# A change to a kernel

A Trainium2 kernel in raw Bass. Each change is traced through the code before it is run; then its result is given, and at the end why.

## The inputs

From the reference program:

~~~python
kernel_name = 'mk_hybrid_d1_jaxref_r8_3cb341'
~~~

The reference program's inputs, by name, type and shape:

~~~text
L0_attn_a_x: float32 [2, 1024, 128]
L0_attn_a_W_q: float32 [1024, 128]
L0_attn_a_W_k: float32 [1024, 128]
L0_attn_a_W_v: float32 [1024, 128]
L0_attn_a_W_o: float32 [128, 1024]
L0_attn_b_W_Iq: float32 [128, 128]
L0_attn_b_W_Ik: float32 [128, 128]
L0_attn_b_W_Iw: float32 [4, 128]
L0_attn_b_gate_bias: float32 [4]
L0_attn_b_head_importance_bias: float32 [16]
L0_attn_b_W_q: float32 [128, 128]
L0_attn_b_W_k: float32 [128, 128]
L0_attn_b_W_v: float32 [128, 128]
L0_attn_b_W_gv: float32 [128, 128]
L0_attn_b_W_go: float32 [128, 128]
L0_attn_b_W_o: float32 [128, 128]
L0_ffn_router_w: float32 [8, 128]
L0_ffn_W1: float32 [8, 128, 512]
L0_ffn_b1: float32 [8, 512]
L0_ffn_W2: float32 [8, 512, 128]
L0_ffn_b2: float32 [8, 128]
~~~

## The kernel

This version passes the check below. Parts that the changes do not touch are left out, as marked.

~~~python
from contextlib import ExitStack
import concourse.bass as bass
import numpy as np
from concourse import mybir
F32 = mybir.dt.float32
BF16 = mybir.dt.bfloat16
I32 = mybir.dt.int32
ALU = mybir.AluOpType
ACT = mybir.ActivationFunctionType
AX_X = mybir.AxisListType.X
P = 128
BATCH, SEQ, D = 2, 1024, 128
TOKENS = BATCH * SEQ
TILES = TOKENS // P
QT = SEQ // P
GROUPS = TILES // 4
# ... lines 17 to 19 left out
HEADS, HD = 16, 8
IDX_HEADS, D_IDX = 4, 32
HPI = HEADS // IDX_HEADS
# ... lines 23 to 25 left out
PAIRS = BATCH * IDX_HEADS
SPLITS = 6
Q_PART = [0, 1, 2, 0, 1, 0]
K_PART = [0, 0, 0, 1, 1, 2]
M_ROWS = 2
STACK = M_ROWS + SPLITS * HD
VW = HD + 1
MASKED = -1.0e30
TAKEN = -3.0e38
FUTURE = -2.0e38
FLOOR = -1.0e38
# ... lines 37 to 42 stand in the diff
EREST = CAP - EROWS
ORDER = [0, 2, 4, 6, 7, 5, 3, 1]
UNITS = [(hi, qt) for hi in range(IDX_HEADS) for qt in ORDER]
# ... lines 46 to 63 left out
EGROUPS = [(0, 512 * g, [P] * 4) for g in range(4)] + [
    (e, TOKENS + (e - 1) * CAP, [P, P, EREST]) for e in range(1, EXPERTS)]
EGROUPS = EGROUPS[4:] + EGROUPS[:4]
ETILE = []
_n = 0
for _g in EGROUPS:
# ... lines 70 to 75 stand in the diff
        self.index, self.engine, self.nth, self.count = {}, [], [], {"act": 0, "dve": 0}
    def add(self, key, engine):
        self.index[key] = len(self.engine)
        self.engine.append(engine)
        self.count[engine] += 1
        self.nth.append(self.count[engine])
    def fill(self, pe, key):
        n = self.index[key]
        if n >= 8:
            pe.wait_ge(self.freed[self.engine[n - 8]], self.nth[n - 8])
        return n % 8
    def read(self, engine, key):
        n = self.index[key]
        engine.wait_ge(self.ready, n + 1)
        return n % 8
def hybrid_block(nc, x, Wq_a, Wk_a, Wv_a, Wo_a, W_Iq, W_Ik, gate_bias, W_q, W_k, W_v, W_gv, W_go, W_o,
                 router_w, W1, b1, W2, b2, rope_cos, rope_sin, out):
    with ExitStack() as ctx:
        def sb(name, shape, dt=F32):
            return ctx.enter_context(nc.sbuf_tensor(name, shape, dt))
        def sem(name):
            return ctx.enter_context(nc.semaphore(name))
        def dram(name, shape, dt=F32):
            return nc.dram_tensor(name, shape, dt, kind="Internal").ap()
        PS = ctx.enter_context(nc.psum_tensor("PS", [P, 8, 512], F32))
        ident = sb("ident", [P, P])
# ... lines 102 to 108 stand in the diff
        X = sb("X", [P, TILES, D])
        XN = sb("XN", [P, TILES, D])
        XNT = sb("XNT", [P, TOKENS])
        stats = sb("stats", [P, TILES, 6])
        meanvar = sb("meanvar", [P, TILES, 2])
        std = sb("std", [P, TILES])
        rstd = sb("rstd", [P, TILES])
        eps = sb("eps", [P, 1])
        big = sb("big", [P, 3, 2048])
        wbT = sb("wbT", [P, 8, P])
        wswT = sb("wswT", [P, 2, P])
        rw = sb("rw", [EXPERTS, P])
        rwT = sb("rwT", [P, EXPERTS])
        b1r = sb("b1r", [EXPERTS * FC, P])
        b1T = sb("b1T", [P, EXPERTS * FC])
        b2r = sb("b2r", [1, EXPERTS * D])
        gbr = sb("gbr", [1, PAIRS])
        neg_gb = sb("neg_gb", [P, PAIRS])
# ... lines 127 to 130 left out
        arena = sb("arena", [P, 15360])
        wa = [arena[:, 1024 * i:1024 * (i + 1)].rearrange("p (c d) -> p c d", d=P) for i in range(4)]
        wb = arena[:, 4096:5120].rearrange("p (c d) -> p c d", d=P)
        wo_t = arena[:, 5120:6144].rearrange("p (c d) -> p c d", d=P)
        XG = arena[:, 0:GTILES * D].rearrange("p (j d) -> p j d", d=D)
# ... lines 136 to 142 stand in the diff
        BIAS = [arena[:, 7168 + 512 * i:7168 + 512 * (i + 1)].bitcast(BF16) for i in range(4)]
        KS = [arena[:, 9216 + 1024 * i:9216 + 1024 * (i + 1)].bitcast(BF16)
              .rearrange("p (a n) -> p a n", a=2) for i in range(2)]
        QSw = [arena[:, 11264 + 2048 * i:11264 + 2048 * (i + 1)] for i in range(2)]
        QS = [v.bitcast(BF16).rearrange("p (a b n) -> p a b n", a=2, b=2) for v in QSw]
# ... lines 148 to 152 left out
        VALL = sb("VALL", [P, PAIRS, QT, HPI, VW])
        OALL = XNT[:, :].rearrange("p (n t c) -> p n t c", n=PAIRS, t=QT)
        GO = big[:, 0, :].rearrange("p (t d) -> p t d", d=D)
# ... lines 156 to 164 stand in the diff
        mh = [sb(f"mh{i}", [P, 2, P], BF16) for i in range(2)]
        rden = sb("rden", [P, HPI])
        lg = sb("lg", [P, TILES, EXPERTS])
        r8a = sb("r8a", [P, TILES, EXPERTS])
        r8b = sb("r8b", [P, TILES, EXPERTS])
        ex = sb("ex", [P, TILES, EXPERTS])
# ... lines 171 to 177 stand in the diff
        pos = sb("pos", [P, TILES], I32)
        XS = dram("XS", [SLOTS, D])
# ... lines 180 to 183 left out
        wa_loaded = [sem(f"wa_loaded{i}") for i in range(4)]
        small_loaded = sem("small_loaded")
        experts_loaded = sem("experts_loaded")
        consts_set = sem("consts_set")
# ... lines 188 to 190 left out
        ps_ready = sem("ps_ready")
        act_freed, dve_freed = sem("act_freed"), sem("dve_freed")
        var_ready, std_ready, xn_ready, xnT_ready = sem("var_ready"), sem("std_ready"), sem("xn_ready"), sem("xnT_ready")
        dve_step = sem("dve_step")
        prepared = sem("prepared")
# ... lines 196 to 208 stand in the diff
        staged_qkv = [sem(f"staged_qkv{s}") for s in range(2)]
        ld_ready, expk_ready, nexp_ready, key_ready, top_step, bias_ready = (
            sem("ld_ready"), sem("expk_ready"), sem("nexp_ready"), sem("key_ready"), sem("top_step"), sem("bias_ready"))
        mx_ready, mx_read, mh_ready, mt_ready, mrow_ready = (
            sem("mx_ready"), sem("mx_read"), sem("mh_ready"), sem("mt_ready"), sem("mrow_ready"))
        key_step, bias_step, mx_step = sem("key_step"), sem("bias_step"), sem("mx_step")
        st_ready, prob_ready, pv_step, ot_ready, ft_ready, fin_step, o_ready = (
            sem("st_ready"), sem("prob_ready"), sem("pv_step"), sem("ot_ready"), sem("ft_ready"), sem("fin_step"), sem("o_ready"))
        o_stored = sem("o_stored")
        LOOP_SEMS = [ld_ready, expk_ready, nexp_ready, key_ready, top_step, bias_ready, mx_ready, mx_read, mh_ready,
                     mt_ready, mrow_ready, key_step, bias_step, mx_step, st_ready, prob_ready, pv_step, ot_ready, ft_ready,
                     fin_step, o_ready, o_stored]
# ... lines 221 to 227 stand in the diff
            for g in range(GROUPS):
                bk.add(("xT", k, g), "act")
# ... lines 230 to 232 left out
        def plan_ffn(f):
            bk.add(("logits", f), "dve")
# ... lines 235 to 240 stand in the diff
                for c in range(FC):
                    bk.add(("h", f, g, c), "act" if c % 2 else "dve")
# ... lines 243 to 246 left out
        for b in range(BATCH):
            bk.add(("G", b), "act")
            for i in range(4):
# ... lines 250 to 267 stand in the diff
        plan_residual(1)
        plan_xt(4)
        plan_ffn(1)
# ... lines 271 to 311 stand in the diff
            sp.dma_start(b1r[:, :], b1.rearrange("e (c p) -> (e c) p", p=P)).then_inc(small_loaded, 16)
            sp.dma_start(b2r[:, :], b2.rearrange("(a e) d -> a (e d)", a=1)).then_inc(small_loaded, 16)
# ... lines 314 to 322 stand in the diff
            whole = SLOTS // P
            sp.dma_start(XS[0:whole * P, :].rearrange("(p j) d -> p (j d)", p=P),
                         arena[:, 8192:8192 + whole * D]).then_inc(slots_zeroed, 16)
            sp.dma_start(XS[whole * P:SLOTS, :], arena[0:SLOTS - whole * P, 8192:8192 + D]).then_inc(slots_zeroed, 16)
# ... lines 327 to 345 left out
            sp.dma_start(rcos, rope_cos).then_inc(rope_loaded, 16)
            sp.dma_start(rsin, rope_sin).then_inc(rope_loaded, 16)
            for o in range(2):
                sp.wait_ge(idx_ready, GROUPS * (o + 1))
# ... lines 350 to 378 stand in the diff
                                 ).then_inc(o_stored, 16)
                sp.wait_ge(o_stored, 16 * IDX_HEADS)
                sp.wait_ge(iter_done, 4 * it + 4)
                sp.sem_inc(iter_seen, 1)
# ... lines 383 to 395 left out
        def _(pool):
            steps = [0]
            def step(ins):
                steps[0] += 1
                ins.then_inc(pool_step, 1)
# ... lines 401 to 406 stand in the diff
                           allow_small_or_imprecise_dtypes=True))
            for e in range(EXPERTS):
                step(pool.memset(pow16[:, e:e + 1], float(16 ** e)))
                step(pool.memset(slot_base[:, e:e + 1], float(TOKENS + (e - 1) * CAP if e else 0)))
# ... lines 411 to 418 stand in the diff
                step(pool.tensor_copy(ident4_b[:, h, :], ident[:, :]))
            settle()
            pool.sem_inc(consts_set, 1)
            pool.memset(arena[:, 8192:8192 + SLOTS // P * D], 0.0).then_inc(arena_zeroed, 1)
# ... lines 423 to 426 left out
            pool.sem_inc(consts_set, 1)
# ... lines 428 to 435 stand in the diff
                pool.wait_ge(scattered, 16 * TILES * (f + 1))
# ... lines 437 to 445 left out
            for s in range(2):
                step(pool.memset(KS[s][0:M_ROWS, :, :], 1.0))
# ... lines 448 to 453 stand in the diff
                    w = P * (qt + 1)
# ... lines 455 to 461 left out
                    pool.affine_select(out=kv[:, w - P:w], in_=kv[:, w - P:w], pattern=[[-1, P]], compare_op=ALU.is_ge,
                                       fill=FUTURE, base=0, channel_multiplier=1).then_inc(key_step, 1)
# ... lines 464 to 487 left out
                pool.sem_inc(iter_done, 1)
                pool.wait_ge(iter_go, it + 1)
                pool.sem_inc(iter_seen, 1)
# ... lines 491 to 518 stand in the diff
            for j, name in enumerate(("AT", "C")):
# ... lines 520 to 537 stand in the diff
                for i in range(4):
                    k = bk.read(act, ("U", b, i))
                    if b == 1 and i == 0:
                        act.wait_ge(ps_ready, bk.index[("M", 0)] + 1)
# ... lines 542 to 547 stand in the diff
                if f == 0:
# ... lines 549 to 552 left out
                for g, (e, s0, rows) in enumerate(EGROUPS):
                    n = sum(rows)
                    for c in range(1, FC, 2):
# ... lines 556 to 558 left out
                        act.activation(H[g % 2][:, c, 0:n], PS[:, k, 0:n], ACT.Relu,
                                       bias=b1T[:, FC * e + c:FC * e + c + 1]).then_inc(act_freed, 1)
# ... lines 561 to 565 left out
                    if rows[-1] < P:
                        act.copy(XG[0:rows[-1], j + full, :], y[0:rows[-1], full, :]).then_inc(h_ready, 1)
                    h_count[0] += 1 + (rows[-1] < P)
                    act.wait_ge(h_ready, h_count[0])
# ... lines 570 to 575 stand in the diff
            for o in range(2):
                for c in range(GROUPS):
                    k = bk.read(act, ("idx", o, c))
# ... lines 579 to 591 stand in the diff
                    hi, qt = UNITS[j]
# ... lines 593 to 639 left out
                act.wait_ge(ft_ready, NU)
# ... lines 641 to 647 stand in the diff
        def _(pe):
# ... lines 649 to 664 stand in the diff
                for a in range(4):
                    ins = pe.transpose(PS[:, k, P * a:P * a + P], wa[3][:, 4 * i + a, :], ident[:, :])
                ins.then_inc(ps_ready, 1)
# ... lines 668 to 715 left out
            def ffn(f, k_ln):
# ... lines 717 to 725 left out
                for g in range(GROUPS):
                    k = bk.fill(pe, ("keyrow", f, g))
                    for a in range(4):
# ... lines 729 to 734 stand in the diff
                    e, s0, rows = EGROUPS[g]
# ... lines 736 to 741 left out
                for g, (e, s0, rows) in enumerate(EGROUPS):
# ... lines 743 to 752 left out
                    for a, r in enumerate(rows):
                        y = PS[0:r, k, D * a:D * a + D]
                        mm(y, ones[0:1, 0:r], b2r[:, D * e:D * e + D], True, False)
# ... lines 756 to 761 stand in the diff
            for o in range(2):
                for c in range(GROUPS):
# ... lines 764 to 777 stand in the diff
            mm(PS[:, 6, 0:P], mh[0][:, 0, :], mh[0][:, 1, :])
            with pe.Fori(0, BATCH) as it:
                def loads(hi):
                    return 2 * it + (hi // 2 + 1)
                def indexer(j):
                    hi, qt = UNITS[j]
# ... lines 784 to 884 left out
        def _(dve):
            steps = [0]
            def step(ins):
                steps[0] += 1
                ins.then_inc(dve_step, 1)
            def settle():
                dve.wait_ge(dve_step, steps[0])
            def do(ins):
                step(ins)
                settle()
# ... lines 895 to 915 left out
            def over_tiles(v):
                return v.unsqueeze(1).to_broadcast([P, TILES, EXPERTS])
            def over_experts(v):
                return v.unsqueeze(2).to_broadcast([P, TILES, EXPERTS])
            def pick(dst, table):
                do(dve.tensor_tensor(r8b[:, :, :], og[:, 0, :, :], table, ALU.mult))
                do(dve.tensor_reduce(dst, r8b[:, :, :], AX_X, ALU.add))
            def ffn(f):
# ... lines 924 to 938 left out
                dve.sem_inc(onehot_ready, 1)
                pick(pw, over_tiles(pow16[:, :]))
                do(dve.tensor_tensor(skey[:, :], prob, pw, ALU.mult))
                dve.sem_inc(skey_ready, 1)
# ... lines 943 to 967 stand in the diff
                for e in range(2, EXPERTS):
# ... lines 969 to 979 stand in the diff
                        n = sum(rows)
# ... lines 981 to 991 left out
                for g in range(GROUPS):
                    xs = X[:, 4 * g:4 * g + 4, :]
                    ins = dve.tensor_tensor(xs, xs, XN[:, 4 * g:4 * g + 4, :], ALU.add)
# ... lines 995 to 1003 left out
            dve.wait_ge(prepared, 9)
# ... lines 1005 to 1039 stand in the diff
                    kv = KEY[j % 3][:, 0:P * (qt + 1)]
                    if r == 0:
# ... lines 1042 to 1057 left out
                def max_parts(j, part):
                    hl = mh[j % 2][:, :, :].rearrange("p a (b c) -> p a b c", b=2)
                    nm = negm[:, :].rearrange("p (a b) -> p a b", a=2)
                    if part == 0:
                        dve.wait_ge(mx_read, MX_BASE[j + 1])
                        if P * (UNITS[j][1] + 1) > 512:
                            ins = dve.tensor_tensor(negm[:, :], mx[:, 0, :], mx[:, 1, :], ALU.min)
# ... lines 1065 to 1144 left out
~~~

## The check

Each version is built for the chip and then run in the instruction-level simulator with its race detector on. The run must end, and the outputs must be finite and agree with the reference within bounds. A version can fail by a data race, a semaphore race, a deadlock, NaN or inf, wrong values, a read of memory that it has not written, or a refusal by the build. The simulator fills memory that was never written with NaN and refuses most reads of bytes that still belong to an earlier tile.

## Change 1, to the kernel above

~~~diff
--- before.py
+++ after.py
@@ -37,6 +37,7 @@
 SINK_KEY = 3.0e38
 EXPERTS, FF = 8, 512
 FC = FF // P
+HALF = TILES // 2
 CAP = 320
 SLOTS = TOKENS + (EXPERTS - 1) * CAP
 EROWS = 2 * P
@@ -70,6 +71,7 @@
     ETILE.append(_n)
     _n += len(_g[2])
 GTILES = _n
+ROPES = [(o, c) for b in range(BATCH) for o in range(2) for c in (2 * b, 2 * b + 1)]
 class Banks:
     def __init__(self, ready, freed):
         self.ready, self.freed = ready, freed
@@ -102,7 +104,8 @@
         ident_b = sb("ident_b", [P, P], BF16)
         ident4_b = sb("ident4_b", [P, HPI, P], BF16)
         ones = sb("ones", [P, P])
-        earlier = sb("earlier", [P, P])
+        later = sb("later", [P, P])
+        ones_b = sb("ones_b", [P, 1], BF16)
         expert_m8 = sb("expert_m8", [P, EXPERTS])
         pow16 = sb("pow16", [P, EXPERTS])
         slot_base = sb("slot_base", [P, EXPERTS])
@@ -136,7 +139,8 @@
         XGT = [arena[:, 4736 + 512 * i:4736 + 512 * (i + 1)] for i in range(2)]
         H = [arena[:, 5760 + 2048 * i:5760 + 2048 * (i + 1)].rearrange("p (f n) -> p f n", f=FC) for i in range(2)]
         KR = arena[:, 9856:9856 + 2048]
-        junk = arena[:, 11904:11904 + 2048]
+        ABOVE = [arena[:, 11904 + 512 * i:11904 + 512 * (i + 1)].bitcast(BF16) for i in range(3)]
+        TIED = [arena[:, 13440 + 64 * i:13440 + 64 * (i + 1)].bitcast(BF16) for i in range(2)]
         EXPK = [arena[:, 1024 * i:1024 * (i + 1)] for i in range(2)]
         KEY = [arena[:, 2048 + 1024 * i:2048 + 1024 * (i + 1)] for i in range(3)]
         PROB = [arena[:, 5120 + 512 * i:5120 + 512 * (i + 1)] for i in range(4)]
@@ -156,9 +160,10 @@
         SG = [sb(f"SG{i}", [P, D]) for i in range(2)]
         rcos = arena[:, 0:1024]
         rsin = arena[:, 1024:2048]
-        rt = [arena[:, 2048 + 512 * i:2048 + 512 * (i + 1)] for i in range(4)]
+        rsum = [arena[:, 2048 + 512 * i:2048 + 512 * (i + 1)] for i in range(3)]
+        rtmp = arena[:, 3584:4096]
         parts = [arena[:, 4096 + 768 * i:4096 + 768 * (i + 1)].bitcast(BF16)
-                 .rearrange("p (a n) -> p a n", a=3) for i in range(2)]
+                 .rearrange("p (a n) -> p a n", a=3) for i in range(3)]
         top8 = sb("top8", [P, 8])
         mx = sb("mx", [P, 2, HPI])
         negm = sb("negm", [P, HPI])
@@ -171,7 +176,6 @@
         og = sb("og", [P, 2, TILES, EXPERTS])
         r1 = sb("r1", [P, 8, TILES])
         skey = sb("skey", [P, TILES])
-        acc = sb("acc", [P, TILES, 3])
         cs = sb("cs", [P, 2, EXPERTS])
         ovr = sb("ovr", [P, EXPERTS])
         ovp = sb("ovp", [P, EXPERTS])
@@ -196,13 +200,17 @@
         g_ready, u_ready, m_ready = sem("g_ready"), sem("u_ready"), sem("m_ready")
         logit_ready, exp_ready, onehot_ready, skey_ready, kr_ready, pos_ready = (
             sem("logit_ready"), sem("exp_ready"), sem("onehot_ready"), sem("skey_ready"), sem("kr_ready"), sem("pos_ready"))
+        above_ready, above_read = sem("above_ready"), sem("above_read")
+        tied_ready, tied_read = sem("tied_ready"), sem("tied_read")
         scattered = sem("scattered")
         group_loaded = [sem(f"group_loaded{g}") for g in range(len(EGROUPS))]
         xgT_ready, h_ready, y_ready, y_stored, gathered = (
             sem("xgT_ready"), sem("h_ready"), sem("y_ready"), sem("y_stored"), sem("gathered"))
         idx_ready, idx_stored = sem("idx_ready"), sem("idx_stored")
         rope_loaded, parts_ready = sem("rope_loaded"), sem("parts_ready")
-        parts_stored = [sem(f"parts_stored{i}") for i in range(2)]
+        parts_stored = [sem(f"parts_stored{i}") for i in range(len(ROPES))]
+        rsum_ready, part0_ready, rest_ready, part1_ready = (
+            sem("rsum_ready"), sem("part0_ready"), sem("rest_ready"), sem("part1_ready"))
         sg_ready, v_ready = sem("sg_ready"), sem("v_ready")
         zero_rows_set, stack_ready = sem("zero_rows_set"), sem("stack_ready")
         staged_idx = [sem(f"staged_idx{s}") for s in range(2)]
@@ -221,7 +229,7 @@
         iter_done, iter_seen, iter_go = sem("iter_done"), sem("iter_seen"), sem("iter_go")
         res_ready, out_stored = sem("res_ready"), sem("out_stored")
         bk = Banks(ps_ready, {"act": act_freed, "dve": dve_freed})
-        PREP = ["wbT0", "wbT1", "small", "woT0", "woT1"] + [f"AT{i}" for i in range(4)] + [f"C{i}" for i in range(4)]
+        PREP = ["woT0", "woT1"] + [f"AT{i}" for i in range(4)] + [f"C{i}" for i in range(4)]
         for k in PREP:
             bk.add(k, "act")
         def plan_xt(k):
@@ -235,6 +243,8 @@
             bk.add(("counts", f), "dve")
             for g in range(GROUPS):
                 bk.add(("keyrow", f, g), "act")
+            for half in range(2):
+                bk.add(("rank", f, half), "dve")
             n = len(EGROUPS)
             bk.add(("gx", f, 0), "dve")
             for g in range(n):
@@ -250,18 +260,20 @@
                 bk.add(("U", b, i), "act")
             bk.add(("M", b), "act")
         plan_residual(0)
+        for k in ("wbT0", "wbT1", "small"):
+            bk.add(k, "act")
         plan_xt(1)
         plan_ffn(0)
         plan_xt(2)
         for o in range(2):
             for c in range(GROUPS):
                 bk.add(("idx", o, c), "act")
-        for o in range(2):
-            for c in range(GROUPS):
-                bk.add(("rope", o, c), "dve")
-                bk.add(("ropesw", o, c), "dve")
-        for t in range(TILES):
-            bk.add(("vg", t), "dve")
+        for o, c in ROPES:
+            bk.add(("rope", o, c), "dve")
+            bk.add(("ropesw", o, c), "dve")
+            if (o, c) == ROPES[len(ROPES) // 2 - 1]:
+                for t in range(TILES):
+                    bk.add(("vg", t), "dve")
         LOOP_START = len(bk.engine)
         loop_free = {e: bk.count[e] for e in ("act", "dve")}
         plan_xt(3)
@@ -271,41 +283,33 @@
         Y_STORES = 16 * sum(1 + (rows[-1] < P) for _, _, rows in EGROUPS)
         LN_AT = {0: 0, 1: 1, 2: 2, 4: 3}
         block = ctx.enter_context(nc.Block())
-        def stage_pair(sp, s, n):
+        stacks = dram("stacks", [BATCH, 2, IDX_HEADS, 2, 2, HD, SPLITS, SEQ], BF16)
+        stacks_by_row = stacks.rearrange("b o n a c d s t -> b o (n a c d) s t")
+        stacks_by_head = stacks.rearrange("b o n a c d s t -> b o n c (d s) a t")
+        idx_by_pair = dram("idx_by_pair", [2, PAIRS, D_IDX, SEQ])
+        STACK_RUNS = [[(0, 3, 0), (3, 2, 0), (5, 1, 0)], [(0, 3, 0), (3, 2, 1), (5, 1, 2)]]
+        VALLf = VALL[:, :, :, :, :].rearrange("p n t h v -> p (n t h v)")
+        def stage_pair(sp, s, b, hi):
+            n = IDX_HEADS * b + hi
             for o, dst in ((0, IQ[s]), (1, IK[s])):
-                sp.dma_start(dst, idx_n[o, n]).then_inc(staged_idx[s], 16)
-            for i in range(SPLITS):
-                for par in range(2):
-                    r = 64 * par + M_ROWS + HD * i
-                    sp.dma_start(QS[s][r:r + HD, :, par, :], part_n[n, 0, Q_PART[i], par]).then_inc(staged_qkv[s], 16)
-                    sp.dma_start(KS[s][r:r + HD, :, :], part_n[n, 1, K_PART[i], par]).then_inc(staged_qkv[s], 16)
+                sp.dma_start(dst, idx_by_pair[o, bass.ds(n, 1)].rearrange("n d t -> (n d) t")).then_inc(staged_idx[s], 16)
             for par in range(2):
                 r = 64 * par
+                for o, dst in ((0, QS[s][:, :, par, :]), (1, KS[s])):
+                    src = stacks_by_head[bass.ds(b, 1), o, hi, par].rearrange("b r a t -> (b r) a t")
+                    sp.dma_start(dst[r + M_ROWS:r + STACK, :, :], src).then_inc(staged_qkv[s], 16)
                 sp.dma_start(QS[s][r:r + M_ROWS, :, par, :], QS[s][r:r + M_ROWS, :, 1 - par, :]).then_inc(staged_qkv[s], 16)
             nv = QT * HPI * VW
             sp.dma_start(VA[s][:, :], VALLf[:, bass.ds(nv * n, nv)]).then_inc(staged_qkv[s], 16)
-        IDX_DMAS, QKV_DMAS = 2, 4 * SPLITS + 2 + 1
-        VALLf = VALL[:, :, :, :, :].rearrange("p n t h v -> p (n t h v)")
-        class Parts:
-            def __getitem__(self, k):
-                n, o, part, par = k
-                if isinstance(n, int):
-                    return parts_by_pair[n, o, part, :, par].rearrange("a d t -> d a t")
-                return parts_by_pair[bass.ds(n, 1), o, part, :, par].rearrange("n a d t -> d (n a) t")
-        class Idx:
-            def __getitem__(self, k):
-                o, n = k
-                if isinstance(n, int):
-                    return idx_by_pair[o, n]
-                return idx_by_pair[o, bass.ds(n, 1)].rearrange("n d t -> (n d) t")
-        part_n, idx_n = Parts(), Idx()
-        parts_by_pair = dram("parts_by_pair", [PAIRS, 2, 3, 2, 2, HD, SEQ], BF16)
-        idx_by_pair = dram("idx_by_pair", [2, PAIRS, D_IDX, SEQ])
+        IDX_DMAS, QKV_DMAS = 2, 7
         @block.sync
         def _(sp):
             xt = x.rearrange("b (t p) d -> p (b t) d", p=P)
             sp.dma_start(X[:, 0:8, :], xt[:, 0:8, :]).then_inc(x_loaded, 16)
             sp.dma_start(X[:, 8:16, :], xt[:, 8:16, :]).then_inc(x_loaded, 16)
+            sp.dma_start(wa[3].rearrange("p c d -> p (c d)"), Wo_a).then_inc(wa_loaded[3], 16)
+            for i, w in enumerate((Wq_a, Wk_a, Wv_a)):
+                sp.dma_start(wa[i], w.rearrange("(c p) d -> p c d", p=P)).then_inc(wa_loaded[i], 16)
             for i, w in enumerate((W_Iq, W_Ik, W_q, W_k, W_v, W_gv, W_go, W_o)):
                 sp.dma_start(wb[:, i, :], w).then_inc(small_loaded, 16)
             sp.dma_start(rw[:, :], router_w).then_inc(small_loaded, 16)
@@ -314,9 +318,6 @@
             for b in range(BATCH):
                 sp.dma_start(gbr[:, b * IDX_HEADS:(b + 1) * IDX_HEADS],
                              gate_bias.rearrange("(a e) -> a e", a=1)).then_inc(small_loaded, 16)
-            sp.dma_start(wa[3].rearrange("p c d -> p (c d)"), Wo_a).then_inc(wa_loaded[3], 16)
-            for i, w in enumerate((Wq_a, Wk_a, Wv_a)):
-                sp.dma_start(wa[i], w.rearrange("(c p) d -> p c d", p=P)).then_inc(wa_loaded[i], 16)
             sp.dma_start(W1s[:, :, :], W1.rearrange("e p f -> p e f")).then_inc(experts_loaded, 16)
             sp.dma_start(W2s[:, :, :, :], W2.rearrange("e (c p) d -> p e c d", p=P)).then_inc(experts_loaded, 16)
             sp.wait_ge(arena_zeroed, 1)
@@ -350,29 +351,30 @@
                 for b in range(BATCH):
                     sp.dma_start(idx_by_pair[o, b * IDX_HEADS:(b + 1) * IDX_HEADS].rearrange("n d t -> (n d) t"),
                                  big[:, o, b * SEQ:(b + 1) * SEQ]).then_inc(idx_stored, 16)
-            for o in range(2):
-                for c in range(GROUPS):
-                    i = GROUPS * o + c
-                    b, t0 = c // 2, (c % 2) * 512
-                    sp.wait_ge(parts_ready, i + 1)
-                    for a in range(3):
-                        for hi in range(IDX_HEADS):
-                            sp.dma_start(parts_by_pair[b * IDX_HEADS + hi, o, a].rearrange("a b d t -> (a b d) t")
-                                         [:, t0:t0 + 512], parts[i % 2][32 * hi:32 * hi + 32, a, :]
-                                         ).then_inc(parts_stored[i % 2], 16)
-            for i in range(2):
-                sp.wait_ge(parts_stored[i], 16 * 12 * GROUPS)
-            sp.wait_ge(idx_stored, 16 * 4)
-            sp.wait_ge(v_ready, TILES)
-            sp.wait_ge(stack_ready, 1)
-            stage_pair(sp, 0, 0)
+            for i, (o, c) in enumerate(ROPES):
+                t0 = (c % 2) * 512
+                sp.wait_ge(parts_ready, i + 1)
+                for s0, n, part in STACK_RUNS[o]:
+                    src = parts[i % 3][:, part:part + n, :]
+                    if n > 1 and o == 1:
+                        src = parts[i % 3][:, part:part + 1, :].to_broadcast([P, n, 512])
+                    sp.dma_start(stacks_by_row[c // 2, o][:, s0:s0 + n, t0:t0 + 512], src).then_inc(parts_stored[i], 16)
+                if i == len(ROPES) // 2 - 1:
+                    sp.wait_ge(idx_stored, 16 * 4)
+                    sp.wait_ge(v_ready, TILES)
+                    sp.wait_ge(stack_ready, 1)
+                    for k in range(i + 1):
+                        sp.wait_ge(parts_stored[k], 16 * len(STACK_RUNS[0]))
+                    stage_pair(sp, 0, 0, 0)
+            for k in range(len(ROPES) // 2, len(ROPES)):
+                sp.wait_ge(parts_stored[k], 16 * len(STACK_RUNS[0]))
             def iteration(it, last):
                 n0 = IDX_HEADS * it
-                stage_pair(sp, 1, n0 + 1)
+                stage_pair(sp, 1, it, 1)
                 for hi in range(IDX_HEADS):
                     if hi < 2 or (hi == 2 and not last):
                         sp.wait_ge(pv_step, KB_BASE[QT * (hi + 1)] * HPI)
-                        stage_pair(sp, hi % 2, n0 + hi + 2)
+                        stage_pair(sp, hi % 2, it + (hi + 2) // IDX_HEADS, (hi + 2) % IDX_HEADS)
                 for hi in range(IDX_HEADS):
                     sp.wait_ge(o_ready, QT * (hi + 1))
                     sp.dma_start(XNT[:, bass.ds(256 * (n0 + hi), 256)], OST[hi][:, :, :].rearrange("p t c -> p (t c)")
@@ -401,6 +403,7 @@
             def settle():
                 pool.wait_ge(pool_step, steps[0])
             step(pool.memset(ones[:, :], 1.0))
+            step(pool.memset(ones_b[:, :], 1.0))
             step(pool.memset(ident[:, :], 0.0))
             step(pool.memset(eps[:, :], LN_EPS))
             step(pool.iota(expert_m8[:, :], [[1, EXPERTS]], base=-EXPERTS, channel_multiplier=0,
@@ -411,8 +414,8 @@
             settle()
             step(pool.affine_select(out=ident[:, :], in_=ident[:, :], pattern=[[-1, P]], compare_op=ALU.not_equal,
                                     fill=1.0, base=0, channel_multiplier=1))
-            step(pool.affine_select(out=earlier[:, :], in_=ones[:, :], pattern=[[-1, P]], compare_op=ALU.is_gt,
-                                    fill=0.0, base=0, channel_multiplier=1))
+            step(pool.affine_select(out=later[:, :], in_=ones[:, :], pattern=[[1, P]], compare_op=ALU.is_gt,
+                                    fill=0.0, base=0, channel_multiplier=-1))
             settle()
             step(pool.tensor_copy(ident_b[:, :], ident[:, :]))
             for h in range(HPI):
@@ -428,8 +431,9 @@
             def move_tokens(f):
                 if f == 0:
                     pool.wait_ge(slots_zeroed, 32)
-                pool.wait_ge(pos_ready, f + 1)
                 for t in range(TILES):
+                    if t % HALF == 0:
+                        pool.wait_ge(pos_ready, 2 * f + t // HALF + 1)
                     pool.indirect_dma_start(out=XS[:, :], out_offset=bass.IndirectOffsetOnAxis(ap=pos[:, t:t + 1], axis=0),
                                             in_=XN[:, t, :], in_offset=None).then_inc(scattered, 16)
                 pool.wait_ge(y_stored, Y_STORES * (f + 1))
@@ -448,6 +452,13 @@
                 step(pool.memset(KS[s][64:64 + M_ROWS, :, :], 1.0))
             settle()
             pool.sem_inc(stack_ready, 1)
+            for i in range(len(ROPES)):
+                pool.wait_ge(part1_ready, i + 1)
+                pool.tensor_tensor(parts[i % 3][:, 2, :], rsum[i % 3], parts[i % 3][:, 1, :], ALU.subtract
+                                   ).then_inc(parts_ready, 1)
+            pool.wait_ge(parts_ready, len(ROPES))
+            for i in range(len(ROPES) - 3, len(ROPES)):
+                pool.wait_ge(parts_stored[i], 48)
             with pool.Fori(0, BATCH) as it:
                 def key(j):
                     hi, qt = UNITS[j]
@@ -491,28 +502,12 @@
             move_tokens(1)
         @block.scalar
         def _(act):
-            def copy_out(key, dst, src, done, func=ACT.Copy, **kw):
-                act.activation(dst, src, func, **kw).then_inc(done, 1)
-            for i in range(2):
-                k = bk.read(act, f"wbT{i}")
-                src = PS[:, k, :].rearrange("p (a d) -> p a d", d=P)
-                act.copy(wbT[:, 4 * i:4 * i + 4, :], src).then_inc(prepared, 1)
-                if i == 0:
-                    for o in range(2):
-                        pr = src[:, 2 + o, :].rearrange("p (c r) -> p c r", r=2)
-                        dw = wswT[:, o, :].rearrange("p (c r) -> p c r", r=2)
-                        act.copy(dw[:, :, 0], pr[:, :, 1]).then_inc(prepared, 1)
-                        act.copy(dw[:, :, 1], pr[:, :, 0]).then_inc(prepared, 1)
-                    act.wait_ge(prepared, 5)
-                else:
-                    act.wait_ge(prepared, 6)
-                act.sem_inc(act_freed, 1)
-            k = bk.read(act, "small")
-            act.copy(rwT[:, :], PS[:, k, 0:EXPERTS]).then_inc(prepared, 1)
-            act.copy(b1T[:, :], PS[:, k, 64:64 + EXPERTS * FC]).then_inc(prepared, 1)
-            act.mul(neg_gb[:, :], PS[:, k, 128:128 + PAIRS], -1.0).then_inc(prepared, 1)
-            act.wait_ge(prepared, 9)
-            act.sem_inc(act_freed, 1)
+            def deviations(k):
+                act.wait_ge(var_ready, k + 1)
+                if k == 0:
+                    act.wait_ge(consts_set, 1)
+                act.activation(std[:, :], meanvar[:, :, 1], ACT.Sqrt, bias=eps[:, 0:1]).then_inc(std_ready, 1)
+            deviations(0)
             for i in range(2):
                 k = bk.read(act, f"woT{i}")
                 act.copy(wo_t[:, 4 * i:4 * i + 4, :], PS[:, k, :].rearrange("p (a d) -> p a d", d=P)).then_inc(act_freed, 1)
@@ -520,18 +515,15 @@
                 for i in range(4):
                     k = bk.read(act, f"{name}{i}")
                     act.copy(big[:, j, 512 * i:512 * i + 512], PS[:, k, :]).then_inc(act_freed, 1)
-            def transposed(k):
-                if k in (0, 1, 2, 4):
-                    act.wait_ge(var_ready, LN_AT[k] + 1)
-                    if k == 0:
-                        act.wait_ge(consts_set, 1)
-                    act.activation(std[:, :], meanvar[:, :, 1], ACT.Sqrt, bias=eps[:, 0:1]).then_inc(std_ready, 1)
+            def transposed(k, norm=True):
+                if norm:
+                    deviations(LN_AT[k])
                 if k == 3:
                     act.wait_ge(xn_ready, TILES * (k + 1))
                 for g in range(GROUPS):
                     b = bk.read(act, ("xT", k, g))
                     act.copy(XNT[:, 512 * g:512 * g + 512], PS[:, b, :]).then_inc(act_freed, 1)
-            transposed(0)
+            transposed(0, False)
             for b in range(BATCH):
                 k = bk.read(act, ("G", b))
                 act.copy(G[:, b, :], PS[:, k, 0:P]).then_inc(act_freed, 1)
@@ -542,6 +534,14 @@
                     act.copy(big[:, 2, 512 * i:512 * i + 512], PS[:, k, :]).then_inc(act_freed, 1)
                 k = bk.read(act, ("M", b))
                 act.mul(M[:, b, :], PS[:, k, 0:P], DK_A ** -0.5).then_inc(act_freed, 1)
+            def values_and_gates():
+                act.wait_ge(idx_stored, 64)
+                for t in range(TILES):
+                    k = bk.read(act, ("vg", t))
+                    act.activation(GO[:, t, :], PS[:, k, 256:384], ACT.Sigmoid).then_inc(sg_ready, 1)
+                    if t >= 2:
+                        act.wait_ge(v_ready, t - 1)
+                    act.activation(SG[t % 2][:, :], PS[:, k, 128:256], ACT.Sigmoid).then_inc(sg_ready, 1)
             def ffn(f):
                 act.wait_ge(logit_ready, f + 1)
                 act.activation(ex[:, :, :], r8a[:, :, :], ACT.Exp).then_inc(exp_ready, 1)
@@ -570,6 +570,26 @@
                     act.sem_inc(act_freed, 1)
                     act.sem_inc(y_ready, 1)
             h_count = [0]
+            for i in range(2):
+                k = bk.read(act, f"wbT{i}")
+                src = PS[:, k, :].rearrange("p (a d) -> p a d", d=P)
+                act.copy(wbT[:, 4 * i:4 * i + 4, :], src).then_inc(prepared, 1)
+                if i == 0:
+                    for o in range(2):
+                        pr = src[:, 2 + o, :].rearrange("p (c r) -> p c r", r=2)
+                        dw = wswT[:, o, :].rearrange("p (c r) -> p c r", r=2)
+                        act.copy(dw[:, :, 0], pr[:, :, 1]).then_inc(prepared, 1)
+                        act.copy(dw[:, :, 1], pr[:, :, 0]).then_inc(prepared, 1)
+                    act.wait_ge(prepared, 5)
+                else:
+                    act.wait_ge(prepared, 6)
+                act.sem_inc(act_freed, 1)
+            k = bk.read(act, "small")
+            act.copy(rwT[:, :], PS[:, k, 0:EXPERTS]).then_inc(prepared, 1)
+            act.copy(b1T[:, :], PS[:, k, 64:64 + EXPERTS * FC]).then_inc(prepared, 1)
+            act.mul(neg_gb[:, :], PS[:, k, 128:128 + PAIRS], -1.0).then_inc(prepared, 1)
+            act.wait_ge(prepared, 9)
+            act.sem_inc(act_freed, 1)
             transposed(1)
             ffn(0)
             transposed(2)
@@ -579,13 +599,17 @@
                     act.copy(big[:, o, 512 * c:512 * c + 512], PS[:, k, :]).then_inc(idx_ready, 1)
                     act.wait_ge(idx_ready, GROUPS * o + c + 1)
                     act.sem_inc(act_freed, 1)
-            act.wait_ge(idx_stored, 64)
-            for t in range(TILES):
-                k = bk.read(act, ("vg", t))
-                act.activation(GO[:, t, :], PS[:, k, 256:384], ACT.Sigmoid).then_inc(sg_ready, 1)
-                if t >= 2:
-                    act.wait_ge(v_ready, t - 1)
-                act.activation(SG[t % 2][:, :], PS[:, k, 128:256], ACT.Sigmoid).then_inc(sg_ready, 1)
+            for i in range(len(ROPES) + 1):
+                if i < len(ROPES):
+                    act.wait_ge(rsum_ready, i + 1)
+                    if i >= 3:
+                        act.wait_ge(parts_stored[i - 3], 16 * len(STACK_RUNS[0]))
+                    act.copy(parts[i % 3][:, 0, :], rsum[i % 3]).then_inc(part0_ready, 1)
+                if i >= 1:
+                    act.wait_ge(rest_ready, i)
+                    act.copy(parts[(i - 1) % 3][:, 1, :], rsum[(i - 1) % 3]).then_inc(part1_ready, 1)
+                if i == len(ROPES) // 2 - 1:
+                    values_and_gates()
             act.wait_ge(dve_freed, loop_free["dve"])
             with act.Fori(0, BATCH) as it:
                 def expk(j):
@@ -641,7 +665,7 @@
                 act.sem_inc(iter_done, 1)
                 act.wait_ge(iter_go, it + 1)
                 act.sem_inc(iter_seen, 1)
-            transposed(3)
+            transposed(3, False)
             transposed(4)
             ffn(1)
         @block.tensor
@@ -649,16 +673,6 @@
             def mm(out_, lhsT, rhs, start=True, stop=True):
                 return pe.matmul(out_, lhsT, rhs, start=start, stop=stop, skip_group_check=True)
             pe.wait_ge(consts_set, 1)
-            pe.wait_ge(small_loaded, 16 * 13)
-            for i in range(2):
-                k = bk.fill(pe, f"wbT{i}")
-                for a in range(4):
-                    ins = pe.transpose(PS[:, k, P * a:P * a + P], wb[:, 4 * i + a, :], ident[:, :])
-                ins.then_inc(ps_ready, 1)
-            k = bk.fill(pe, "small")
-            pe.transpose(PS[:, k, 0:EXPERTS], rw[:, :], ident[0:EXPERTS, 0:EXPERTS])
-            pe.transpose(PS[:, k, 64:64 + EXPERTS * FC], b1r[:, :], ident[0:EXPERTS * FC, 0:EXPERTS * FC])
-            mm(PS[:, k, 128:128 + PAIRS], ones[0:1, :], gbr[:, :]).then_inc(ps_ready, 1)
             pe.wait_ge(wa_loaded[3], 16)
             for i in range(2):
                 k = bk.fill(pe, f"woT{i}")
@@ -729,6 +743,23 @@
                         t = 4 * g + a
                         ins = pe.transpose(PS[:, k, P * a:P * a + P], skey[:, t:t + 1].to_broadcast([P, P]), ident[:, :])
                     ins.then_inc(ps_ready, 1)
+                for half in range(2):
+                    k = bk.fill(pe, ("rank", f, half))
+                    for j in range(TILES):
+                        n = (2 * f + half) * TILES + j
+                        pe.wait_ge(above_ready, n + 1)
+                        for t in range(HALF):
+                            ins = mm(PS[:, k, t:t + 1], ABOVE[n % 3][:, P * t:P * t + P], ones_b[:, :],
+                                     j == 0 and t == 0, j == TILES - 1)
+                        ins.then_inc(above_read, 1)
+                        if j // HALF == half:
+                            m = (2 * f + half) * HALF + j % HALF
+                            pe.wait_ge(tied_ready, m + 1)
+                            t = j % HALF
+                            mm(PS[:, k, t:t + 1], TIED[m % 2], ones_b[:, :], False, False).then_inc(tied_read, 1)
+                    pe.wait_ge(above_read, (2 * f + half + 1) * TILES)
+                    pe.wait_ge(tied_read, (2 * f + half + 1) * HALF)
+                    pe.sem_inc(ps_ready, 1)
                 if f == 0:
                     pe.wait_ge(experts_loaded, 32)
                 def gx(g):
@@ -756,6 +787,16 @@
                         for c in range(FC):
                             ins = mm(y, H[g % 2][:, c, P * a:P * a + r], W2s[:, e, c, :], False, c == FC - 1)
                     ins.then_inc(ps_ready, 1)
+            pe.wait_ge(small_loaded, 16 * 13)
+            for i in range(2):
+                k = bk.fill(pe, f"wbT{i}")
+                for a in range(4):
+                    ins = pe.transpose(PS[:, k, P * a:P * a + P], wb[:, 4 * i + a, :], ident[:, :])
+                ins.then_inc(ps_ready, 1)
+            k = bk.fill(pe, "small")
+            pe.transpose(PS[:, k, 0:EXPERTS], rw[:, :], ident[0:EXPERTS, 0:EXPERTS])
+            pe.transpose(PS[:, k, 64:64 + EXPERTS * FC], b1r[:, :], ident[0:EXPERTS * FC, 0:EXPERTS * FC])
+            mm(PS[:, k, 128:128 + PAIRS], ones[0:1, :], gbr[:, :]).then_inc(ps_ready, 1)
             transposes(1)
             ffn(0, 1)
             transposes(2)
@@ -764,14 +805,14 @@
                     after_act(("xT", 2, c))
                     k = bk.fill(pe, ("idx", o, c))
                     mm(PS[:, k, :], wbT[:, o, :], XNT[:, 512 * c:512 * c + 512]).then_inc(ps_ready, 1)
-            for o in range(2):
-                for c in range(GROUPS):
-                    for name, w in (("rope", wbT[:, 2 + o, :]), ("ropesw", wswT[:, o, :])):
-                        k = bk.fill(pe, (name, o, c))
-                        mm(PS[:, k, :], w, XNT[:, 512 * c:512 * c + 512]).then_inc(ps_ready, 1)
-            for t in range(TILES):
-                k = bk.fill(pe, ("vg", t))
-                mm(PS[:, k, 0:384], XNT[:, P * t:P * t + P], wbT[:, 4:7, :]).then_inc(ps_ready, 1)
+            for i, (o, c) in enumerate(ROPES):
+                for name, w in (("rope", wbT[:, 2 + o, :]), ("ropesw", wswT[:, o, :])):
+                    k = bk.fill(pe, (name, o, c))
+                    mm(PS[:, k, :], w, XNT[:, 512 * c:512 * c + 512]).then_inc(ps_ready, 1)
+                if i == len(ROPES) // 2 - 1:
+                    for t in range(TILES):
+                        k = bk.fill(pe, ("vg", t))
+                        mm(PS[:, k, 0:384], XNT[:, P * t:P * t + P], wbT[:, 4:7, :]).then_inc(ps_ready, 1)
             pe.wait_ge(act_freed, loop_free["act"])
             pe.wait_ge(dve_freed, loop_free["dve"])
             pe.wait_ge(stack_ready, 1)
@@ -943,25 +984,9 @@
                 k = bk.read(dve, ("counts", f))
                 dve.tensor_reduce(cs[:, :, :], PS[:, k, 0:2 * P].rearrange("p (a t e) -> p a e t", a=2, e=EXPERTS),
                                   AX_X, ALU.add).then_inc(dve_freed, 1)
-                do(dve.memset(acc[:, :, :], 0.0))
-                dve.wait_ge(act_freed, bk.nth[bk.index[("keyrow", f, GROUPS - 1)]])
-                for t in range(TILES):
-                    own = skey[:, t:t + 1]
-                    if t:
-                        step(dve.tensor_scalar(junk[:, 0:P * t], KR[:, 0:P * t], own, 0.0, ALU.is_ge, ALU.add,
-                                               accum_out=acc[:, t, 0:1]))
-                        settle()
-                    step(dve.tensor_scalar(junk[:, P * t:TOKENS], KR[:, P * t:TOKENS], own, 0.0, ALU.is_gt, ALU.add,
-                                           accum_out=acc[:, t, 1:2]))
-                    settle()
-                    step(dve.scalar_tensor_tensor(out=junk[:, P * t:P * t + P], in0=KR[:, P * t:P * t + P], scalar=own,
-                                                  in1=earlier[:, :], op0=ALU.is_equal, op1=ALU.mult,
-                                                  accum_out=acc[:, t, 2:3]))
-                    settle()
-                do(dve.tensor_reduce(rin, acc[:, :, :], AX_X, ALU.add))
-                pick(base, over_tiles(cs[:, 1, :]))
-                do(dve.tensor_tensor(rin, rin, base, ALU.subtract))
-                do(dve.tensor_scalar(dropped, rin, float(CAP), None, ALU.is_ge))
+                suffix, diff = pw, over
+                dve.wait_ge(dve_freed, bk.nth[bk.index[("counts", f)]])
+                pick(suffix, over_tiles(cs[:, 1, :]))
                 do(dve.tensor_scalar(ovr[:, :], cs[:, 0, :], -float(CAP), 0.0, ALU.add, ALU.max))
                 do(dve.memset(ovp[:, 0:1], 0.0))
                 do(dve.tensor_scalar(ovp[:, 1:2], cs[:, 0, 0:1], -float(CAP), None, ALU.add))
@@ -969,11 +994,38 @@
                     do(dve.tensor_tensor(ovp[:, e:e + 1], ovp[:, e - 1:e], ovr[:, e - 1:e], ALU.add))
                 pick(base, over_tiles(slot_base[:, :]))
                 pick(over, over_tiles(ovp[:, :]))
-                do(dve.tensor_tensor(over, over, base, ALU.subtract))
-                do(dve.tensor_tensor(over, over, dropped, ALU.mult))
-                do(dve.tensor_tensor(base, base, rin, ALU.add))
-                do(dve.tensor_tensor(base, base, over, ALU.add))
-                dve.tensor_copy(pos[:, :], base).then_inc(pos_ready, 1)
+                do(dve.tensor_tensor(diff, over, base, ALU.subtract))
+                for half in range(2):
+                    c0 = HALF * P * half
+                    for j in range(TILES):
+                        n = (2 * f + half) * TILES + j
+                        if n >= 3:
+                            dve.wait_ge(above_read, n - 2)
+                        if j < 2:
+                            dve.wait_ge(act_freed, bk.nth[bk.index[("keyrow", f, 2 * half + 1)]])
+                        own = skey[:, j:j + 1]
+                        cut = min(max(P * (j + 1) - c0, 0), HALF * P)
+                        if cut:
+                            ins = dve.tensor_scalar(ABOVE[n % 3][:, 0:cut], KR[:, c0:c0 + cut], own, None, ALU.is_lt)
+                        if cut < HALF * P:
+                            ins = dve.tensor_scalar(ABOVE[n % 3][:, cut:HALF * P], KR[:, c0 + cut:c0 + HALF * P], own,
+                                                    None, ALU.is_le)
+                        ins.then_inc(above_ready, 1)
+                        if j // HALF == half:
+                            m = (2 * f + half) * HALF + j % HALF
+                            if m >= 2:
+                                dve.wait_ge(tied_read, m - 1)
+                            dve.scalar_tensor_tensor(out=TIED[m % 2], in0=KR[:, P * j:P * j + P], scalar=own,
+                                                     in1=later[:, :], op0=ALU.is_equal, op1=ALU.mult
+                                                     ).then_inc(tied_ready, 1)
+                    k = bk.read(dve, ("rank", f, half))
+                    ts = slice(HALF * half, HALF * half + HALF)
+                    do(dve.tensor_tensor(rin[:, ts], PS[:, k, 0:HALF], suffix[:, ts], ALU.subtract))
+                    dve.sem_inc(dve_freed, 1)
+                    step(dve.scalar_tensor_tensor(out=dropped[:, ts], in0=rin[:, ts], scalar=float(CAP), in1=diff[:, ts],
+                                                  op0=ALU.is_ge, op1=ALU.mult))
+                    do(dve.tensor_tensor(base[:, ts], base[:, ts], rin[:, ts], ALU.add))
+                    dve.tensor_tensor(pos[:, ts], base[:, ts], dropped[:, ts], ALU.add).then_inc(pos_ready, 1)
                 for g in range(-1, len(EGROUPS)):
                     if g >= 0:
                         e, s0, rows = EGROUPS[g]
@@ -1005,35 +1057,41 @@
             ffn(0)
             layer_norm(2)
             dve.wait_ge(rope_loaded, 32)
-            for o in range(2):
-                for c in range(GROUPS):
-                    i = GROUPS * o + c
-                    cols = slice((c % 2) * 512, (c % 2) * 512 + 512)
-                    k = bk.read(dve, ("rope", o, c))
-                    dve.tensor_tensor(rt[0], PS[:, k, :], rcos[:, cols], ALU.mult).then_inc(dve_freed, 1)
-                    k = bk.read(dve, ("ropesw", o, c))
-                    dve.tensor_tensor(rt[1], PS[:, k, :], rsin[:, cols], ALU.mult).then_inc(dve_freed, 1)
-                    dve.wait_ge(dve_freed, bk.nth[bk.index[("ropesw", o, c)]])
-                    do(dve.tensor_tensor(rt[0], rt[0], rt[1], ALU.add))
-                    if i >= 2:
-                        dve.wait_ge(parts_stored[i % 2], 16 * 12 * (i // 2))
-                    pt = parts[i % 2]
-                    do(dve.tensor_copy(pt[:, 0, :], rt[0]))
-                    do(dve.tensor_tensor(rt[0], rt[0], pt[:, 0, :], ALU.subtract))
-                    do(dve.tensor_copy(pt[:, 1, :], rt[0]))
-                    dve.tensor_tensor(pt[:, 2, :], rt[0], pt[:, 1, :], ALU.subtract).then_inc(parts_ready, 1)
-                    dve.wait_ge(parts_ready, i + 1)
-            dve.wait_ge(consts_set, 2)
-            for t in range(TILES):
-                k = bk.read(dve, ("vg", t))
-                dve.wait_ge(sg_ready, 2 * t + 2)
-                b, kb = t // QT, t % QT
-                dve.tensor_tensor(VALL[:, b * IDX_HEADS:(b + 1) * IDX_HEADS, kb, :, 0:HD],
-                                  PS[:, k, 0:P].rearrange("p (n h d) -> p n h d", n=IDX_HEADS, h=HPI),
-                                  SG[t % 2][:, :].rearrange("p (n h d) -> p n h d", n=IDX_HEADS, h=HPI),
-                                  ALU.mult).then_inc(v_ready, 1)
-                dve.wait_ge(v_ready, t + 1)
-                dve.sem_inc(dve_freed, 1)
+            def rotate(i):
+                o, c = ROPES[i]
+                cols = slice((c % 2) * 512, (c % 2) * 512 + 512)
+                if i >= 3:
+                    dve.wait_ge(parts_ready, i - 2)
+                k = bk.read(dve, ("rope", o, c))
+                dve.tensor_tensor(rsum[i % 3], PS[:, k, :], rcos[:, cols], ALU.mult).then_inc(dve_freed, 1)
+                k = bk.read(dve, ("ropesw", o, c))
+                if i:
+                    dve.wait_ge(rsum_ready, i)
+                dve.tensor_tensor(rtmp, PS[:, k, :], rsin[:, cols], ALU.mult).then_inc(dve_freed, 1)
+                dve.wait_ge(dve_freed, bk.nth[bk.index[("ropesw", o, c)]])
+                dve.tensor_tensor(rsum[i % 3], rsum[i % 3], rtmp, ALU.add).then_inc(rsum_ready, 1)
+            def values_and_gates():
+                dve.wait_ge(consts_set, 2)
+                for t in range(TILES):
+                    k = bk.read(dve, ("vg", t))
+                    dve.wait_ge(sg_ready, 2 * t + 2)
+                    b, kb = t // QT, t % QT
+                    dve.tensor_tensor(VALL[:, b * IDX_HEADS:(b + 1) * IDX_HEADS, kb, :, 0:HD],
+                                      PS[:, k, 0:P].rearrange("p (n h d) -> p n h d", n=IDX_HEADS, h=HPI),
+                                      SG[t % 2][:, :].rearrange("p (n h d) -> p n h d", n=IDX_HEADS, h=HPI),
+                                      ALU.mult).then_inc(v_ready, 1)
+                    dve.wait_ge(v_ready, t + 1)
+                    dve.sem_inc(dve_freed, 1)
+            for i in range(len(ROPES) + 1):
+                if i < len(ROPES):
+                    rotate(i)
+                if i >= 1:
+                    dve.wait_ge(part0_ready, i)
+                    dve.wait_ge(rsum_ready, i)
+                    v = rsum[(i - 1) % 3]
+                    dve.tensor_tensor(v, v, parts[(i - 1) % 3][:, 0, :], ALU.subtract).then_inc(rest_ready, 1)
+                if i == len(ROPES) // 2 - 1:
+                    values_and_gates()
             with dve.Fori(0, BATCH) as it:
                 def top(j, r):
                     hi, qt = UNITS[j]
~~~

### Trace

1. Hunks in order.
 - Constants and `ROPES` are added.
 - SBUF: `later`, `ones_b` added; `junk` becomes `ABOVE` x3 (arena 11904..13440) and `TIED` x2 (13440..13568); `rsum` x3, `rtmp`; third `parts` (to 6400); `acc` dropped.
 - Semaphores: `above_*`, `tied_*`, eight `parts_stored`, four rope semaphores.
 - Bank plan: `wbT`/`small` move after residual 0; `rank` keys added; rope split around `vg`.
 - Sync: `stacks` DRAM layout, new `stage_pair`, load order, stores interleaved with staging.
 - Pool: constants, two-step `pos_ready`, third rope part.
 - Act: `deviations`, moved weight copies, rope copies.
 - PE: moved weight transposes, rank matmuls, rope order.
 - DVE: rank comparison, positions, `rotate`.

2. Spaces. Each `ABOVE` is 512 fp32 words = 1024 bf16 = `HALF * P`; each `TIED` is 64 words = 128 bf16. KR ends at 11904, so nothing overlaps. The zero source for XS spans 8192..12416 (SLOTS = 4288, whole = 33), which touches KR and ABOVE[0]. The old junk touched it too. DVE writes ABOVE only after `act_freed` reaches a keyrow copy; the act wait on slot zeroing would sit in left-out lines. KR itself lies in that source and is written by that same copy, so the ordering is unchanged.

3. Moved weight transposes. Small loads number 8+1+1+1+2 = 13, matching `16 * 13`. The plan is woT, AT, C, xT0, G/U/M, residual, wbT0, wbT1, small, xT1; PE and act follow it where printed. `prepared` reaches 1+4+1+3 = 9, and DVE waits for 9 directly before `ffn(0)`. wb (4096..5120) shares bytes with XGT[0] (4736..): can DVE overwrite it early? No: `prepared` 9 follows the PE reads. Whether a left-out PE line waits on `prepared` earlier cannot be seen. An xT1 `act_freed` value still implies the weight copies.

4. `deviations(0)` runs first on act and needs `var_ready` 1 and `consts_set`. PE's woT fills do not depend on it. Calls with norm are k = 0 (separately), 1, 2, 4, as before; k = 3 passes False.

5. Rank arithmetic. At tile j, partition p holds token 128j+p. For columns before `cut`, a token is counted if `KR < own`; later columns use `is_le`, so earlier ties count. Half 0: j=0 cut 128, j=7 cut 1024, j=15 cut 1024. Half 1: j=0 cut 0, j=8 cut 128, j=15 cut 1024. `later` keeps ones where c - p > 0, and TIED adds equal earlier tokens within the tile. This equals the old descending rank. bf16 zeros and ones are exact, and the sum is fp32.

6. Rank PSUM. Only j=0, t=0 has start; it clears the bank over all four quadrants. Do columns 1..7 then add stale data? The Trainium skill's PSUM page says a matmul without the first flag overwrites where the bit is clear, so their first writes overwrite. TIED always follows all eight ABOVE matmuls of its j. Output columns are distinct in one open group, so no second clear arises. Act and DVE use other banks until `ps_ready`.

7. Rank slots. n=3 waits `above_read` 2-1 = 1, so n=0 is read; n=31 waits 29, so n=28 is read. m=2 waits `tied_read` 1; m=15 waits 14. When cut is 128, two DVE writes share one increment on the second. Does it cover the first? The PSUM page gives VectorE a strict FIFO queue, and the VectorE page says the next op does not start until the pipe drains; it covers. PE waits for both read counts before `pe.sem_inc(ps_ready, 1)`, so the last TIED matmul (after above's final one) is covered. KR half 0 needs keyrows 0 and 1, half 1 needs 2 and 3: index `2 * half + 1` fits.

8. Positions. `suffix` uses `pw`, whose last printed read is the settled skey product. `diff = over - base`; dropped is `(rin >= CAP) * diff`; pos = base + rin + dropped, the old formula. The settle after base also counts the dropped step. Pool waits `2f+1` at t=0 and `2f+2` at t=8.

9. Stack layout. Row order n, a, c, d is 128 rows, matching old `32*hi + 16a + 8par + d`. Q runs give parts 0,1,2,0,1,0; K runs give 0,0,0,1,1,2. Rows are now (d s) rather than (s d), but for both Q and K, so the contraction is the same. The destination is 48 rows, 2..50 off r; source [48, 2, 1024]. Broadcast is only on a source, which the DMA page permits. Staging count: 2·(2+1)+1 = 7. `bass.ds` with plain ints was already used for VALLf.

10. Rope pipeline. `rotate(3)` waits `parts_ready` 1, so pool finished with rsum[0], and act before it. Act i=3 waits 48 on store 0 (three DMAs); act i=7 waits on store 4. The remainder waits `part0_ready`, act's second copy waits `rest_ready`, pool waits `part1_ready`. rtmp reuse waits the previous `rsum_ready`. No chain lacks an edge.

11. Hang around i=3? DVE has done `rotate(3)` and act has done part 0 of i=3, then both enter values; PE emits vg after rope 3. Sync has stored 0..2 and blocks on `parts_ready` 4, which comes after values from trip 4: rotate(4) needs only `parts_ready` 2, act needs store 1. Then sync sees `v_ready` 16, stages pair 0 and stores 4..7. Trip 8 closes remainder 7. It drains.

12. Loop entry. Pool KEY (2048..5120) covers rsum, rtmp and parts; pool waits all `parts_ready` and stores 5, 6, 7, the last user of each buffer, older ones being chained through act. EXPK over rcos/rsin waits `dve_freed`. PROB (5120..) overlaps parts[1], parts[2]; the loop internals are left out, but the probabilities follow masked keys that pool makes after its waits. Early staging writes KS/QS at 9216 and above, clear of 0..6400.

13. Weighing: no certain fault appears. The riskiest access is reuse of `parts` and the loop's KEY over stores still in flight; `pool.wait_ge(parts_stored[i], 48)` closes it. The remaining doubt is in unseen lines. The forecast is a pass.

Verdict before the run: it passes the check (chance of passing: 80 in 100).

### Result

The version passed the check.

## Why change 1 passed

A near version failed with a data race:

~~~text
RaceCondition: Single-core race (core 0)
WRITE(arena) without proper synchronization with prior op READ(arena) that updates parts_stored6 to 48, but this WRITE only waited on parts_stored6 >= 0. The prior op is SDMA packets on HWDGE queue of SP (qSPDynamicHW) engines 0,1,2,3,4,5,6,7,8,9,10,11,12,13,14,15 (#94 on engine 0).
Prior Instruction I-176 :  SP DMACopy out=[dt.bfloat16@stacks_set+2364416:[[6144, 128], [1, 512]]] in=[dt.bfloat16@arena_set+9216:[[30720, 128], [1, 512]]] queue=qSPDynamicHW mode=Copy oob_is_err=True cce_op=AluOpType.bypass single_packet=False ant_dge_precooked=True  update:S[parts_stored6]+=16
[cut]
~~~

From that version to this one:

~~~diff
--- before.py
+++ after.py
@@ -458,4 +458,6 @@
                                    ).then_inc(parts_ready, 1)
             pool.wait_ge(parts_ready, len(ROPES))
+            for i in range(len(ROPES) - 3, len(ROPES)):
+                pool.wait_ge(parts_stored[i], 48)
             with pool.Fori(0, BATCH) as it:
                 def key(j):
~~~

The weak point is the handover of arena words from the rope stage to the loop. `KEY[2]` covers words 4096..5120, which hold `parts[0]` (4096..4864) and the first 256 words of `parts[1]`.

`pool.wait_ge(parts_ready, len(ROPES))` shows only that Pool finished the last third part. The SP queue may still be reading `parts` for its stores.

Act already waits for stores 0 to 4, through `act.wait_ge(parts_stored[i - 3], 16 * len(STACK_RUNS[0]))` up to i = 7. Pool's `part1_ready` waits follow those. Stores 5, 6 and 7, the last user of each buffer, remain. The two added lines wait for them, at 3 DMAs x 16 = 48.

The near version lacked those lines. Its message names a read at bf16 offset 9216, which is word 4608: part 2 of `parts[0]`. That is the third DMA of trip 6, run `(5, 1, 2)`, bringing `parts_stored6` to 48. The write waited on it for >= 0. The message does not print the writer; it is likely Pool's first write into `KEY[2]`, the only printed loop view over that word.

The rule comes from the message and from the DMA page of the Trainium skill: a wait for the full completion count orders a later access after a DMA, and a wait for a smaller count does not.

On a chip. No chip run of this version is shown, and a pass in the simulator leaves that open.

The trace in hindsight. The forecast was right. Steps 12 and 13 decided it: step 12 found the reuse and step 13 quoted the closing wait.

False steps:
- Step 7, "2-1 = 1": `n - 2` at n=3 is 3-2 = 1.
- Step 7, "after above's final one": true for half 1; in half 0 the last TIED matmul is at j=7, before j=15.
- Step 7, "does not start until the pipe drains": the VectorE page adds that an unheld op starts earlier and that DRAIN is no data-visibility fence.
- Step 12, "covers rsum, rtmp and parts": `KEY` ends at 5120, covering `parts[0]` and 256 words of `parts[1]`, none of `parts[2]`.
- Step 2, "nothing overlaps": too wide, since `ABOVE` and `TIED` (11904..13568) share words with the loop's `QSw` views (11264..15360), as `junk` did.

Steps 2 and 3 left waits unseen, and step 12 guessed PROB's ordering from left-out loop lines. The pass settles these for the simulator only.

To carry over. When stores are left in flight so that later work can start sooner, match every reuse of their source bytes with a wait for the full DMA count of the last store from each buffer, the older ones being already waited for; a semaphore saying the source was computed does not cover the store's read.
